# A change to a kernel

A Trainium2 kernel in raw Bass. Each change is traced through the code before it is run; then its result is given, and at the end why.

## The inputs

From the reference program:

~~~python
kernel_name = 'mk_vit_tower_d2_tok_img1024_r4_2260fc'
~~~

The reference program's inputs, by name, type and shape:

~~~text
x: float32 [64, 3, 96, 96]
L0_tok_ln1_w: float32 [768]
L0_tok_W: float32 [256, 768]
L0_tok_ln2_w: float32 [256]
L0_attn_w_qkv: float32 [256, 3072]
L0_attn_reattn_w: float32 [16, 16]
L0_attn_ln_gamma: float32 [16]
L0_attn_ln_beta: float32 [16]
L0_attn_w_out: float32 [1024, 256]
L0_attn_b_out: float32 [256]
L0_ffn_W_in: float32 [2040, 256]
L0_ffn_b_in: float32 [2040]
L0_ffn_W_out: float32 [256, 2040]
L1_attn_w_in: float32 [768, 256]
L1_attn_b_in: float32 [768]
L1_attn_w_out: float32 [256, 256]
L1_attn_b_out: float32 [256]
L1_ffn_gate_w: float32 [256, 16]
L1_ffn_gate_b: float32 [16]
L1_ffn_w1: float32 [16, 256, 352]
L1_ffn_b1: float32 [16, 352]
L1_ffn_w3: float32 [16, 256, 352]
L1_ffn_b3: float32 [16, 352]
L1_ffn_w2: float32 [16, 352, 256]
L1_ffn_b2: float32 [16, 256]
L1_ffn_sw1: float32 [256, 704]
L1_ffn_sb1: float32 [704]
L1_ffn_sw3: float32 [256, 704]
L1_ffn_sb3: float32 [704]
L1_ffn_sw2: float32 [704, 256]
L1_ffn_sb2: float32 [256]
~~~

## The kernel

This version passes the check below. Parts that the changes do not touch are left out, as marked.

~~~python
from contextlib import ExitStack
import numpy as np
import concourse.bass as bass
from concourse import mybir
F32 = mybir.dt.float32
BF16 = mybir.dt.bfloat16
I32 = mybir.dt.int32
U32 = mybir.dt.uint32
ALU = mybir.AluOpType
ACT = mybir.ActivationFunctionType
X = mybir.AxisListType.X
B, L, D = 64, 36, 256
T = B * L
PD = 768
KP = PD // 128
IB = 8
NB = B // IB
TB = IB * L
TT = 96
NT = TB // TT
PAIRS = IB // 2
PT = 2 * L
SLOT = 64
SP2 = SLOT + L
DC = D // 128
H = 16
# ... lines 27 to 30 left out
NG = (L + IG - 1) // IG
LAST = L - (NG - 1) * IG
TREES, NODES = 8, 256
FC = TREES * 2
E_, INTER = 16, 352
SH = 704
SC = (SH + 127) // 128
IC = (INTER + 127) // 128
SLOTS = T * 2
# ... lines 40 to 45 stand in the diff
        out[name] = (at, width)
        at += width
    return out, at
COLS, CW = layout([("ident", 128), ("ones", 128), ("pair", PT), ("own", 2), ("query", IG),
# ... lines 50 to 54 left out
        at, w = COLS[name]
# ... lines 56 to 68 left out
    put("iota", np.tile(np.arange(E_), (128, 1)))
# ... lines 70 to 88 left out
def program(nc, dram, out_dram):
    ctx = ExitStack()
    with ctx:
        def sb(name, shape, dt=F32):
            return ctx.enter_context(nc.sbuf_tensor(name, shape, dt))
        def semaphore(name):
# ... lines 95 to 97 left out
        slot_x = nc.dram_tensor("slot_x", [TILES * 128, D], F32, kind="Internal").ap()
# ... lines 99 to 105 stand in the diff
        def C(name, parts=128):
            at, w = COLS[name]
            return const[0:parts, at:at + w]
        phase1(nc, dram, bank, oh, gate, rank, load, const, C, spill_h, spill_x, slot_x, semaphore)
        phase2(nc, dram, out_dram, bank, oh, gate, rank, load, const, C, spill_h, spill_x, slot_x, slot_y, semaphore)
def wait_apart(eng, sem, value, passed):
    eng.wait_ge(sem, value)
    eng.sem_inc(passed, 1)
class Signal:
    def __init__(self, sem, per, start=0):
        self.sem, self.per, self.start = sem, per, start
    def at(self, rnd, k):
        return rnd * self.per + (self.start + k)
def phase1(nc, dram, bank, oh, gate, rank, load, const, C, spill_h, spill_x, slot_x, semaphore):
    ctx = ExitStack()
    with ctx:
        def sb(name, shape, dt=F32):
            return ctx.enter_context(nc.sbuf_tensor(name, shape, dt))
        def sig(name, per=1, start=0):
            return Signal(semaphore(name), per, start)
# ... lines 126 to 135 left out
        w_gate = sb("w_gate", [128, DC, E_])
        b_gate = sb("b_gate", [TT, E_])
# ... lines 138 to 156 left out
        patch = sb("patch", [TT, NT, PD])
# ... lines 158 to 162 left out
        hM = sb("hM", [TT, NT, D])
        xA = sb("xA", [TT, NT, D])
        xTA = sb("xTA", [128, DC, TB])
# ... lines 166 to 178 left out
        stB = sb("stB", [TT, NT, 6])
        stH = sb("stH", [TT, NT, 6])
        mvH = sb("mvH", [TT, NT, 2])
        rsH = sb("rsH", [TT, 2, NT])
        mvB = sb("mvB", [TT, NT, 2])
        rsB = sb("rsB", [TT, 2, NT])
        hB = sb("hB", [TT, NT, D])
        xB = sb("xB", [TT, NT, D])
        xTB = sb("xTB", [128, DC, TB])
# ... lines 188 to 199 left out
        e1 = soft[0:SP2, :].rearrange("q (h l) -> q h l", h=H)
# ... lines 201 to 213 stand in the diff
        dve_passed = semaphore("dve_passed")
# ... lines 215 to 220 left out
        patch_turned = sig("patch_turned", KP)
# ... lines 222 to 231 left out
        xH_ready = sig("xH_ready", NT)
# ... lines 233 to 235 left out
        qk_ready = sig("qk_ready", 2 * QC)
# ... lines 237 to 243 stand in the diff
        sc_turned = sig("sc_turned", PAIRS)
        sm_steps = sig("sm_steps", 5 * PAIRS)
        exp_done = sig("exp_done", PAIRS)
        mixed = sig("mixed", PAIRS)
# ... lines 248 to 250 left out
        att_ready = sig("att_ready", 2 * PAIRS)
        av_done = sig("av_done", 2 * PAIRS)
        av_ready = sig("av_ready", 2 * PAIRS)
        out0_done = sig("out0_done", 2)
        out0_T = sig("out0_T", 2)
        out0_turned = sig("out0_turned", 1)
# ... lines 257 to 263 stand in the diff
        xB_turned = sig("xB_turned", 3)
        xTB_ready = sig("xTB_ready", 2 * 3)
# ... lines 266 to 282 left out
        r1_turned = sig("r1_turned", PAIRS)
        o1_ready = sig("o1_ready", PAIRS)
        sh_done = sig("sh_done", 2 * SC)
        sh_tanh = sig("sh_tanh", SC)
# ... lines 287 to 300 stand in the diff
            (w_in1[:, :, :], dram["w_in1"]), (w_out1[:, :, :], dram["w_out1"]), (w_sh1[:, :, :], dram["w_sh1"]),
            (w_sh3[:, :, :], dram["w_sh3"]), (w_sh2[:, :, :], dram["w_sh2"]), (w_gate[:, :, :], dram["w_gate"]),
            (b_gate[:, :], dram["b_gate"].partition_broadcast(TT)), (g_ln1[:, :], dram["g_ln1"]),
# ... lines 304 to 308 left out
            (wx[:, :], dram["wx"]),
# ... lines 310 to 337 stand in the diff
                sp.dma_start(dst, src).then_inc(weights_in, 16)
            sp.wait_ge(made, 1)
            for t in range(TILES):
# ... lines 341 to 347 stand in the diff
                    sp.dma_start(spill_x[bass.ds(r * TB, TB), :].rearrange("(j p) d -> p j d", p=TT),
                                 xB[:, :, :]).then_inc(spilled_x.sem, 16)
                if s == "shN":
                    sp.wait_ge(hB_ready.sem, hB_ready.at(r, 3 * NT))
                    sp.dma_start(spill_h[bass.ds(r * TB, TB), :].rearrange("(j p) d -> p j d", p=TT),
                                 hout).then_inc(spilled_h.sem, 16)
# ... lines 354 to 358 left out
        def _(pool):
# ... lines 360 to 366 left out
            def steps(s, r):
                if s == "patch":
                    wait_apart(pool, patch_stats.sem, patch_stats.at(r, 3 * NT), pool_passed)
                    inverse_root(rsA[:, 1, :], rsA[:, 0, :], mvA[:, :, 1], patch_rstd, r, 0, 1e-5)
# ... lines 371 to 377 stand in the diff
                    p = int(s[1:])
                    wait_apart(pool, mixvar.sem, mixvar.at(r, p + 1), pool_passed)
                    nc.gpsimd.tensor_scalar(var[:, 1, :], var[:, 0, :], 1.0 / H, 1e-3,
                                            ALU.mult, ALU.add).then_inc(mix_rstd.sem, 1)
                    pool.wait_ge(mix_rstd.sem, mix_rstd.at(r, 3 * p + 1))
                    nc.gpsimd.tensor_tensor(var[:, 2, :], var[:, 1, :], minus[0:PT, 0:L], ALU.pow).then_inc(mix_rstd.sem, 1)
                    pool.wait_ge(mix_rstd.sem, mix_rstd.at(r, 3 * p + 2))
                    nc.gpsimd.tensor_tensor(own[:, :, :], var[:, 2, :].unsqueeze(1).to_broadcast([PT, 2, L]),
                                            C("own", PT).unsqueeze(2).to_broadcast([PT, 2, L]),
                                            ALU.mult).then_inc(mix_rstd.sem, 1)
                for g, name in enumerate(["outN", "leafN", "o1N"]):
                    if s == name:
                        st, rs, mv, done, k = (statsH, rsH, mvH, rstdH, 0) if g == 0 else (statsB, rsB, mvB, rstdB, g - 1)
                        wait_apart(pool, st.sem, st.at(r, 2 * NT * (k + 1)), pool_passed)
                        inverse_root(rs[:, 1, :], rs[:, 0, :], mv[:, :, 1], done, r, 2 * k, 1e-5)
            rounds(pool, steps)
        @block.scalar
        def _(act):
            def copy(dst, src, sem, **kw):
# ... lines 397 to 406 stand in the diff
                    if bias is None:
                        copy(yTB[:, m, :], bank[5 + m][:, 0:TB], projB_T)
                    else:
                        copy(yTB[:, m, :], bank[5 + m][:, 0:TB], projB_T, bias=bias[:, m:m + 1])
            def steps(s, r):
# ... lines 412 to 447 left out
                if s[0] == "z" and s != f"z{FC}":
# ... lines 449 to 452 left out
                    copy(zb[:, c % 2, :], bank[5 + c % 2][:, 0:TB], z_half, scale=0.5, bias=b_tree2[:, c:c + 1])
                    act.wait_ge(z_half.sem, z_half.at(r, c + 1))
                    nc.scalar.activation(th[:, c % 2, :], zb[:, c % 2, :], ACT.Tanh).then_inc(z_tanh.sem, 1)
# ... lines 456 to 462 stand in the diff
                        copy(q1[:, c, :], bank[5 + c % 2][:, 0:TB], q1_ready, scale=0.25, bias=b_q1[:, c:c + 1])
                if s == "q1b":
# ... lines 465 to 473 left out
                if s[:2] == "s1":
                    p = int(s[3:])
                    act.wait_ge(sm1_steps.sem, sm1_steps.at(r, 8 * p + 4))
                    nc.scalar.activation(e1, e1, ACT.Exp).then_inc(exp1_done.sem, 1)
# ... lines 478 to 484 stand in the diff
                    act.wait_ge(sh_done.sem, sh_done.at(r, 2 * c + 1))
                    if c >= 2:
                        act.wait_ge(sh_up.sem, sh_up.at(r, c - 1))
                    else:
                        act.wait_ge(leaf_ready.sem, leaf_ready.at(r, FC))
# ... lines 490 to 499 stand in the diff
        @block.tensor
        def _(pe):
            def project(dst, weight, x, cols, chunks, sig_, rows=None):
                for k in range(chunks):
                    n = 128 if rows is None else min(128, rows - 128 * k)
                    last = nc.tensor.matmul(dst, weight[0:n, k, cols], x[0:n, k, :], start=k == 0, stop=k == chunks - 1)
                last.then_inc(sig_.sem, 1)
            def turn_out(yT, b0, turned):
                for j in range(NT):
                    for m in range(DC):
                        last = nc.tensor.transpose(bank[b0 + j // 2][0:TT, (j % 2) * D + m * 128:(j % 2) * D + (m + 1) * 128],
                                                   yT[:, m, j * TT:(j + 1) * TT], ident)
                last.then_inc(turned.sem, 1)
            def turn_back(x, b0, turned):
                for j in range(NT):
                    for m in range(DC):
                        last = nc.tensor.transpose(bank[b0 + m][:, j * TT:(j + 1) * TT],
                                                   x[:, j, m * 128:(m + 1) * 128], ident[0:TT, 0:TT])
                last.then_inc(turned.sem, 1)
# ... lines 519 to 526 left out
            def path(r, c):
# ... lines 528 to 530 left out
                nc.tensor.matmul(bank[7][:, 0:TB], toward[:, (c % 2) * 128:(c % 2 + 1) * 128], dec[:, :],
# ... lines 532 to 537 stand in the diff
                        if k >= 2:
                            pe.wait_ge(patch_T.sem, patch_T.at(r, k - 1))
                        for j in range(NT):
                            last = nc.tensor.transpose(bank[k % 2][:, j * TT:(j + 1) * TT],
                                                       patch[:, j, k * 128:(k + 1) * 128], ident[0:TT, 0:TT])
                        last.then_inc(patch_turned.sem, 1)
# ... lines 544 to 560 left out
                if s == "vsum":
                    pe.wait_ge(xsum_ready.sem, xsum_ready.at(r, 1))
                    for c in range(QC):
                        for k in range(DC):
                            last = nc.tensor.matmul(bank[2][:, c * IB:(c + 1) * IB],
# ... lines 566 to 584 stand in the diff
                    for h in range(H):
                        row = slice(64 * (h % 2), 64 * (h % 2) + 64)
                        for m in range(2):
                            t = slice(p * PT + m * L, p * PT + (m + 1) * L)
                            last = nc.tensor.matmul(bank[h % 2][SLOT * m:SLOT * m + L, (h // 2) * L:(h // 2 + 1) * L],
                                                    qk[row, QC + h // 2, t], qk[row, h // 2, t], start=True, stop=True)
                    last.then_inc(sc_done.sem, 1)
                if s[0] == "T":
                    pe.wait_ge(sc_ready.sem, sc_ready.at(r, 2 * p + 2))
                    for c in range(NG):
                        w = IG if c < NG - 1 else LAST
                        last = nc.tensor.transpose(bank[2][0:H * w, c * SP2:(c + 1) * SP2],
                                                   sc[:, c * IG:c * IG + w, :].rearrange("q i h -> q (i h)"),
# ... lines 598 to 604 stand in the diff
                        dst = bank[3][0:PT, c * 128:(c + 1) * 128] if c < NG - 1 else bank[4][0:PT, 0:H * w]
                        mat = mix8[0:H * w, 0:w, :].rearrange("p i g -> p (i g)")
                        last = nc.tensor.matmul(dst, prob[0:H * w, c, :], mat, start=True, stop=True)
# ... lines 608 to 617 stand in the diff
                if s == "outP":
                    pe.wait_ge(av_ready.sem, av_ready.at(r, 2 * PAIRS))
                    for m in range(DC):
                        project(bank[m][:, 0:TB], w_out0, wide, slice(m * 128, (m + 1) * 128), QC, out0_done)
                if s == "outT":
# ... lines 623 to 636 stand in the diff
                    if c:
                        path(r, c - 1)
                if s == f"z{FC}":
                    path(r, FC - 1)
                if s == "leafP0":
                    pe.wait_ge(leaf_ready.sem, leaf_ready.at(r, FC))
# ... lines 643 to 690 left out
                if s[:2] == "sh" and s[2:].isdigit():
# ... lines 692 to 695 left out
                    else:
                        pe.wait_ge(xTB_ready.sem, xTB_ready.at(r, 6))
                    project(bank[5][0:n, 0:TB], w_sh1, xTB, slice(c * 128, c * 128 + n), DC, sh_done)
# ... lines 699 to 716 stand in the diff
                        project(bank[5 + m][:, 0:TB], w_sh2, up, slice(m * 128, (m + 1) * 128), SC, projB, rows=SH)
                if s == "shT":
# ... lines 719 to 721 left out
        def _(dve):
# ... lines 723 to 748 left out
            def stats(src, st, mv, j, sig_, r, k):
                v.bn_stats(st, src).then_inc(sig_.sem, 1)
                wait_apart(dve, sig_.sem, sig_.at(r, k + 1), dve_passed)
                v.bn_aggr(mv[:, j, :], st).then_inc(sig_.sem, 1)
            def norm(dst, src, mv, rs, j, sig_):
                v.tensor_scalar(dst, src, mv[:, j, 0:1], rs[:, 1, j:j + 1], ALU.subtract, ALU.mult).then_inc(sig_.sem, 1)
            def add(r, dst, old, base, turned, tk, sem):
                dve.wait_ge(turned.sem, turned.at(r, tk))
# ... lines 757 to 766 stand in the diff
                    norm(x[:, j, :], src[:, j, :], mv, rs, j, x_ready)
            def steps(s, r):
                if s == "patch":
# ... lines 770 to 779 left out
                if s == "ln2":
                    dve.wait_ge(emb_turned.sem, emb_turned.at(r, 1))
                    dve.wait_ge(patch_norm.sem, patch_norm.at(r, NT))
# ... lines 783 to 788 stand in the diff
                    for j in range(NT):
                        norm(hA[:, j, :], bank[j // 2][0:TT, (j % 2) * D:(j % 2 + 1) * D], mvA, rsA, j, emb_steps)
                    for j in range(NT):
                        dve.wait_ge(emb_steps.sem, emb_steps.at(r, j + 1))
                        v.tensor_tensor(hA[:, j, :], hA[:, j, :], g_ln2[:, :], ALU.mult).then_inc(emb_steps.sem, 1)
                    for j in range(NT):
                        dve.wait_ge(emb_steps.sem, emb_steps.at(r, NT + j + 1))
                        v.tensor_tensor(hA[:, j, :], hA[:, j, :], pos[:, j, :], ALU.add).then_inc(emb_steps.sem, 1)
# ... lines 797 to 802 stand in the diff
                        norm(xA[:, j, :], hA[:, j, :], mvA, rsA, j, xA_ready)
                if s == "qk0":
                    dve.wait_ge(xTA_ready.sem, xTA_ready.at(r, 2))
                    v.tensor_reduce(xsum[:, :, :], xTA[:, :, :].rearrange("p c (m l) -> p c m l", m=IB), X,
                                    ALU.add).then_inc(xsum_ready.sem, 1)
                if s == "vsum":
# ... lines 809 to 820 stand in the diff
                    dve.wait_ge(sc_turned.sem, sc_turned.at(r, p + 1))
# ... lines 822 to 825 left out
                    v.tensor_reduce(pmax[:, 0], view, X, ALU.max).then_inc(sm_steps.sem, 1)
# ... lines 827 to 832 left out
                    v.reciprocal(pmax[:, 2], pmax[:, 1]).then_inc(sm_steps.sem, 1)
                    dve.wait_ge(sm_steps.sem, sm_steps.at(r, k + 4))
                    v.tensor_tensor(pv, pv, pmax[:, 2].unsqueeze(3).to_broadcast([128, NG, 2, L]),
                                    ALU.mult).then_inc(sm_steps.sem, 1)
# ... lines 837 to 842 stand in the diff
                        src = bank[3 + part][0:PT, 0:n * H].rearrange("q (i g) -> q g i", g=H)
                        v.tensor_tensor(att[:, :, :, i0:i1], src.unsqueeze(2).to_broadcast([PT, H, 2, n]),
                                        own[:, :, i0:i1].unsqueeze(1).to_broadcast([PT, H, 2, n]),
                                        ALU.mult).then_inc(att_ready.sem, 1)
                if s[0] == "W":
                    for half in range(2):
# ... lines 849 to 859 stand in the diff
                        e = c - 1
# ... lines 861 to 870 left out
                    if c < FC:
# ... lines 872 to 875 left out
                        v.scalar_tensor_tensor(zb[:, c % 2, :], th[:, c % 2, :], 1.0, zb[:, c % 2, :],
# ... lines 877 to 884 stand in the diff
                    for b in range(2):
                        src = bank[5 + b][0:SP2, 0:8 * L].rearrange("q (h l) -> q h l", l=L)
                        v.tensor_reduce(m1[:, 0, 8 * b:8 * b + 8], src, X, ALU.max).then_inc(sm1_steps.sem, 1)
                    dve.wait_ge(sm1_steps.sem, sm1_steps.at(r, 8 * p + 2))
                    for b in range(2):
                        src = bank[5 + b][0:SP2, 0:8 * L].rearrange("q (h l) -> q h l", l=L)
# ... lines 891 to 893 left out
                if s[:2] == "r1":
# ... lines 895 to 900 left out
                    for b in range(2):
                        bb = slice(8 * b, 8 * b + 8)
                        dst = r1[:, :, :].rearrange("q (c b a) d -> q b c a d", c=2, b=2)[:, b]
                        v.tensor_tensor(dst, m1[:, 1, bb].rearrange("q (c a) -> q c a", c=2).unsqueeze(3).to_broadcast([SP2, 2, 4, 16]),
                                        m1[:, 2, bb].rearrange("q (c a) -> q c a", c=2).unsqueeze(3).to_broadcast([SP2, 2, 4, 16]),
                                        ALU.mult).then_inc(sm1_steps.sem, 1)
                    dve.wait_ge(r1_turned.sem, r1_turned.at(r, p + 1))
                    dve.wait_ge(v1_ready.sem, v1_ready.at(r, 2))
                    tok = slice(p * PT, (p + 1) * PT)
                    v.tensor_tensor(o1[:, :, tok], v1[:, :, tok], bank[7][:, 0:2 * PT].rearrange("q (c t) -> q c t", c=DC),
# ... lines 911 to 917 stand in the diff
                    dve.wait_ge(sh_half.sem, sh_half.at(r, c + 1))
                    dve.wait_ge(sh_tanh.sem, sh_tanh.at(r, c + 1))
                    v.scalar_tensor_tensor(zb[0:nn, c % 2, :], th[0:nn, c % 2, :], 1.0, zb[0:nn, c % 2, :],
                                           ALU.add, ALU.mult).then_inc(sh_silu.sem, 1)
                    dve.wait_ge(sh_silu.sem, sh_silu.at(r, c + 1))
                    dve.wait_ge(sh_done.sem, sh_done.at(r, 2 * c + 2))
                    if c == SC - 1:
# ... lines 925 to 980 stand in the diff
    with ctx:
        def sb(name, shape, dt=F32):
            return ctx.enter_context(nc.sbuf_tensor(name, shape, dt))
# ... lines 984 to 987 left out
        back = sb("back", [TT, 2 * GT, D])
# ... lines 989 to 1047 left out
        turned = bank[0][:, 0:D]
# ... lines 1049 to 1093 left out
            nc.tensor.matmul(bank[0][0:E_, 0:128], load[:, :], C("ones", TT), start=True, stop=True).then_inc(counted, 1)
# ... lines 1095 to 1153 left out
        def _(dve):
# ... lines 1155 to 1204 left out
            for g in range(GT):
                if g % 4 == 0:
                    dve.wait_ge(gathered[g // 4], 16 * 8)
# ... lines 1208 to 1214 stand in the diff
    from concourse.bass_utils import run_bass_kernel_spmd
# ... lines 1216 to 1232 left out
    sh2 = np.zeros((SC * 128, D), f)
# ... lines 1234 to 1266 left out
~~~

## The check

Each version is built for the chip and then run in the instruction-level simulator with its race detector on. The run must end, and the outputs must be finite and agree with the reference within bounds. A version can fail by a data race, a semaphore race, a deadlock, NaN or inf, wrong values, a read of memory that it has not written, or a refusal by the build. The simulator fills memory that was never written with NaN and refuses most reads of bytes that still belong to an earlier tile. The race detector takes semaphore waits and drains, with what follows from them, as order. Queue order serves between TensorE's matmuls and transposes, except in the row-tile case below; on another engine it does not order a compute instruction's write after an earlier compute instruction's read, whatever the distance. It also counts as data races, when nothing orders them, two engines on one PSUM bank and 32-partition quadrant, reads included; two matmuls from different row tiles of one tiling mode into one bank and quadrant; and two Pool instructions in which different Q7 cores both read or both write the same 16 partitions, the cores being counted from each operand's start partition. A wait on an engine's compute instruction covers its earlier compute instructions. Most reads of SBUF or PSUM bytes last written under another tensor's name are refused, padding included.

## Change 1, to the kernel above

~~~diff
--- before.py
+++ after.py
@@ -40,6 +40,8 @@
 TILES = (SLOTS + E_ * 127) // 128
 GT = T // TT
 SETUP = 27
+LOOKED_UP = 2 * NT + 7
+RT_STEPS = LOOKED_UP + 7
 def layout(parts):
     at, out = 0, {}
     for name, width in parts:
@@ -99,7 +101,7 @@
         slot_y = nc.dram_tensor("slot_y", [TILES * 128, D], F32, kind="Internal").ap()
         bank = [ctx.enter_context(nc.psum_tensor(f"bank{i}", [128, 512], F32)) for i in range(8)]
         oh = sb("oh", [TT, 2, GT, E_])
-        gate = sb("gate", [TT, GT, 2])
+        gate = sb("gate", [TT, 2, GT])
         rank = sb("rank", [TT, 2, GT])
         load = sb("load", [TT, E_])
         const = sb("const", [128, CW])
@@ -201,13 +203,14 @@
         yTB = soft[:, :].rearrange("p (c t) -> p c t", c=DC)
         m1 = sb("m1", [SP2, 3, H])
         r1 = sb("r1", [SP2, H, 16])
-        lg = sb("lg", [TT, 2, E_])
-        top = sb("top", [TT, 8])
-        topi = sb("topi", [TT, 8], U32)
-        topf = sb("topf", [TT, 2])
-        gsum = sb("gsum", [TT, 4])
-        both = sb("both", [TT, E_])
-        rk = sb("rk", [TT, 2, E_])
+        lg = sb("lg", [TT, NT, E_])
+        ex = sb("ex", [TT, NT, E_])
+        top = sb("top", [TT, NT, 8])
+        topi = sb("topi", [TT, NT, 8], U32)
+        topf = sb("topf", [TT, NT, 2])
+        gsum = sb("gsum", [TT, 4, NT])
+        both = sb("both", [TT, NT, E_])
+        pick = r1[0:TT, :, :].rearrange("q h d -> q (h d)")[:, 0:2 * NT * E_].rearrange("q (b j e) -> q b j e", b=2, j=NT)
         zero = up[:, SC - 1, 0:D]
         weights_in = semaphore("weights_in")
         pe_passed = semaphore("pe_passed")
@@ -237,7 +240,7 @@
         xsum_ready = sig("xsum_ready", 1)
         vsum_done = sig("vsum_done", 1)
         vbias_ready = sig("vbias_ready", 1)
-        v_done = sig("v_done", PAIRS)
+        v_done = sig("v_done", 2 * PAIRS)
         v_ready = sig("v_ready", 2 * PAIRS)
         sc_done = sig("sc_done", PAIRS)
         sc_ready = sig("sc_ready", 2 * PAIRS)
@@ -257,7 +260,7 @@
         hM_ready = sig("hM_ready", NT)
         statsH = sig("statsH", 2 * NT)
         rstdH = sig("rstdH", 2)
-        hB_ready = sig("hB_ready", 3 * NT)
+        hB_ready = sig("hB_ready", 3 * NT, 1)
         statsB = sig("statsB", 2 * 2 * NT)
         rstdB = sig("rstdB", 2 * 2)
         xB_ready = sig("xB_ready", 2 * NT)
@@ -287,14 +290,14 @@
         sh_half = sig("sh_half", SC)
         sh_silu = sig("sh_silu", SC)
         sh_up = sig("sh_up", SC)
-        lg_done = sig("lg_done", NT)
-        rt_steps = sig("rt_steps", 14 * NT)
-        rt_exp = sig("rt_exp", NT)
-        rank_done = sig("rank_done", NT)
+        lg_done = sig("lg_done", 1)
+        rt_steps = sig("rt_steps", RT_STEPS)
+        rt_exp = sig("rt_exp", 1)
+        rank_done = sig("rank_done", 1)
         spilled_h = sig("spilled_h", 16, 16)
         spilled_x = sig("spilled_x", 16, 16)
         zeroed = semaphore("zeroed")
-        ranked = sig("ranked", 2 * NT)
+        ranked = sig("ranked", 4 + NT)
         loads = [
             (const[:, :], dram["const"]), (w_tok[:, :, :], dram["w_tok"]), (w_qkv[:, :, :], dram["w_qkv"]),
             (w_out0[:, :, :], dram["w_out0"]), (w_tree[:, :, :], dram["w_tree"]), (w_leaf[:, :, :], dram["w_leaf"]),
@@ -310,28 +313,35 @@
         ]
         WEIGHTS = 16 * len(loads)
         ident = C("ident")
-        A_STEPS = (["patch", "turnp", "embed", "turne", "ln2", "xA", "qk0", "qk1", "qk2", "qk3", "vsum", "S0", "V0", "T0"]
-                   + ["M0", "S1", "W0", "V1", "T1", "M1", "S2", "W1", "V2", "T2", "M2", "S3", "W2", "V3", "T3", "M3", "W3"]
-                   + ["outP", "outT", "outN", "outX"])
-        B_STEPS = ([f"z{c}" for c in range(FC + 1)] + ["leafP0", "leafP1", "leafT", "leafN", "leafX", "q1a", "q1b", "q1c"]
-                   + ["s1_0", "r1_0", "s1_1", "r1_1", "s1_2", "r1_2", "s1_3", "r1_3", "o1P", "o1T", "o1N", "o1X"]
-                   + [f"sh{c}" for c in range(SC)] + ["rt0", "rt1", "rt2", "shP", "shT", "shN"])
-        MIXED = """patch turnp embed z0 z1 turne z2 z3 z4 ln2 z5 z6 z7 z8 xA z9 z10 qk0 z11 qk1 z12 qk2 z13 z14 qk3 z15 vsum
-            z16 S0 V0 T0 leafP0 M0 S1 leafP1 leafT W0 V1 T1 leafN M1 S2 leafX q1a q1b q1c W1 V2 T2 s1_0 M2 S3 r1_0 s1_1
-            W2 V3 T3 r1_1 s1_2 M3 r1_2 s1_3 W3 r1_3 outP o1P o1T outT o1N outN o1X sh0 sh1 sh2 sh3 sh4 sh5 rt0 rt1 rt2
-            shP shT shN outX""".split()
+        A_STEPS = """turnp embed turne ln2 ln3 ln4 xA qk0 qk1 qk2 qk3 vsum S0 T0 V0 M0 S1 T1 N0 W0 M1 V1 S2 T2 N1 W1 M2
+            V2 S3 T3 N2 W2 M3 V3 N3 W3 outP outT outN outM outX""".split()
+        B_STEPS = ([f"z{c}" for c in range(FC + 1)] + """leafP0 leafP1 leafT leafN leafM leafX q1a q1b q1c s1_0 r1_0 s1_1
+            r1_1 s1_2 r1_2 s1_3 r1_3 o1P o1T o1N o1M o1X sh0 lg sh1 sh2 sh3 rk sh4 sh5 shP shT shN""".split())
+        MIXED = """turnp embed z0 z1 turne ln2 z2 z3 z4 ln3 z5 z6 ln4 z7 z8 xA z9 z10 qk0 z11 qk1 z12 qk2 z13 z14 qk3 z15 vsum
+            z16 S0 leafP0 T0 V0 leafP1 M0 leafT S1 leafN T1 N0 leafM leafX W0 M1 V1 q1a q1b q1c S2 T2 s1_0 N1 W1 M2 V2
+            r1_0 s1_1 S3 T3 r1_1 s1_2 N2 W2 M3 V3 r1_2 s1_3 r1_3 o1P o1T o1N N3 o1M W3 o1X outP sh0 outT lg outN sh1 sh2
+            outM sh3 rk patch sh4 sh5 outX shP shT shN""".split()
         assert [s for s in MIXED if s in A_STEPS] == A_STEPS and [s for s in MIXED if s in B_STEPS] == B_STEPS
         def rounds(eng, steps):
+            def both_threads(r, last):
+                for s in MIXED:
+                    if s != "patch":
+                        steps(s, r if s in A_STEPS else r - 1)
+                    elif not last:
+                        steps(s, r + 1)
+            steps("patch", 0)
             for s in A_STEPS:
                 steps(s, 0)
-            with eng.Fori(1, NB) as i:
-                for s in MIXED:
-                    steps(s, i if s in A_STEPS else i - 1)
+            steps("patch", 1)
+            with eng.Fori(1, NB - 1) as i:
+                both_threads(i, False)
+            both_threads(NB - 1, True)
             for s in B_STEPS:
                 steps(s, NB - 1)
         block = ctx.enter_context(nc.Block())
         @block.sync
         def _(sp):
+            sp.sem_inc(hB_ready.sem, 1)
             sp.sem_inc(spilled_h.sem, 16)
             sp.sem_inc(spilled_x.sem, 16)
             for dst, src in loads:
@@ -341,7 +351,8 @@
                 sp.dma_start(slot_x[t * 128:(t + 1) * 128, :], zero).then_inc(zeroed, 16)
             def steps(s, r):
                 if s == "patch":
-                    sp.wait_ge(patch_turned.sem, patch_turned.at(r, 0))
+                    if not isinstance(r, int) or r:
+                        sp.wait_ge(patch_turned.sem, patch_turned.at(r - 1, KP))
                     sp.dma_start(patch[:, :, :], dram["patches"][bass.ds(r * TT, TT), :, :]).then_inc(patch_in.sem, 16)
                 if s == "o1X":
                     sp.wait_ge(xB_ready.sem, xB_ready.at(r, 2 * NT))
@@ -371,7 +382,7 @@
                 if s == "ln2":
                     wait_apart(pool, emb_stats.sem, emb_stats.at(r, 2 * NT), pool_passed)
                     inverse_root(rsA[:, 1, :], rsA[:, 0, :], mvA[:, :, 1], emb_rstd, r, 0, 1e-5)
-                if s == "ln2":
+                if s == "ln3":
                     wait_apart(pool, statsA.sem, statsA.at(r, 2 * NT), pool_passed)
                     inverse_root(rsA[:, 1, :], rsA[:, 0, :], mvA[:, :, 1], rstdA, r, 0, 1e-5)
                 if s[0] == "M":
@@ -397,10 +408,10 @@
                 nc.scalar.activation(dst, src, ACT.Identity, **kw).then_inc(sem.sem, 1)
             act.wait_ge(weights_in, WEIGHTS)
             act.wait_ge(made, SETUP)
-            def turn_in(xT, turned, ready, r, k):
+            def turn_in(xT, turned, ready, r, k, base=0):
                 act.wait_ge(turned.sem, turned.at(r, k + 1))
                 for m in range(DC):
-                    copy(xT[:, m, :], bank[(0 if xT is xTA else 5) + m][:, 0:TB], ready)
+                    copy(xT[:, m, :], bank[base + m][:, 0:TB], ready)
             def glueB(r, g, bias):
                 for m in range(DC):
                     act.wait_ge(projB.sem, projB.at(r, 2 * g + m + 1))
@@ -456,7 +467,7 @@
                 if s == "leafP1":
                     glueB(r, 0, None)
                 if s == "leafX":
-                    turn_in(xTB, xB_turned, xTB_ready, r, 1)
+                    turn_in(xTB, xB_turned, xTB_ready, r, 1, 5)
                 if s == "q1a":
                     for c in (0, 1):
                         act.wait_ge(qkv1_done.sem, qkv1_done.at(r, c + 1))
@@ -478,7 +489,7 @@
                 if s == "o1P":
                     glueB(r, 1, b_out1)
                 if s == "o1X":
-                    turn_in(xTB, xB_turned, xTB_ready, r, 2)
+                    turn_in(xTB, xB_turned, xTB_ready, r, 2, 5)
                 if s[:2] == "sh" and s[2:].isdigit():
                     c = int(s[2:])
                     n = min(128, SH - 128 * c)
@@ -490,10 +501,9 @@
                     copy(zb[0:n, c % 2, :], bank[5][0:n, 0:TB], sh_half, scale=0.5, bias=b_sh12[0:n, c:c + 1])
                     act.wait_ge(sh_half.sem, sh_half.at(r, c + 1))
                     nc.scalar.activation(th[0:n, c % 2, :], zb[0:n, c % 2, :], ACT.Tanh).then_inc(sh_tanh.sem, 1)
-                if s[:2] == "rt":
-                    j = int(s[2:])
-                    act.wait_ge(rt_steps.sem, rt_steps.at(r, 14 * j + 3))
-                    nc.scalar.activation(lg[:, 1, :], lg[:, 1, :], ACT.Exp).then_inc(rt_exp.sem, 1)
+                if s == "lg":
+                    act.wait_ge(rt_steps.sem, rt_steps.at(r, NT + 2))
+                    nc.scalar.activation(ex[:, :, :], ex[:, :, :], ACT.Exp).then_inc(rt_exp.sem, 1)
                 if s == "shP":
                     glueB(r, 2, b_sh2)
             rounds(act, steps)
@@ -532,6 +542,8 @@
                                  start=True, stop=True).then_inc(path_done.sem, 1)
             def steps(s, r):
                 if s == "turnp":
+                    if not isinstance(r, int) or r:
+                        pe.wait_ge(xTB_ready.sem, xTB_ready.at(r - 1, 2))
                     for j in range(NT):
                         pe.wait_ge(patch_norm.sem, patch_norm.at(r, j + 1))
                     for k in range(KP):
@@ -566,19 +578,21 @@
                                                     w_qkv[:, k, 2 * INNER + c * 128:2 * INNER + (c + 1) * 128],
                                                     xsum[:, k, :], start=k == 0, stop=k == DC - 1)
                     last.then_inc(vsum_done.sem, 1)
-                p = int(s[1:]) if s[0] in "SVTMW" else 0
+                p = int(s[1:]) if s[0] in "SVTMNW" else 0
                 if s[0] == "V":
-                    if p:
-                        pe.wait_ge(av_ready.sem, av_ready.at(r, 2 * p))
                     for n in range(2):
+                        if p:
+                            pe.wait_ge(av_ready.sem, av_ready.at(r, 2 * (p - 1) + n + 1))
+                        else:
+                            pe.wait_ge(sc_ready.sem, sc_ready.at(r, n + 1))
                         for k in range(DC):
-                            last = nc.tensor.matmul(bank[3 + n][0:PT, :], xTA[:, k, p * PT:(p + 1) * PT],
+                            last = nc.tensor.matmul(bank[n][0:PT, :], xTA[:, k, p * PT:(p + 1) * PT],
                                                     w_qkv[:, k, 2 * INNER + 512 * n:2 * INNER + 512 * (n + 1)],
                                                     start=k == 0, stop=k == DC - 1)
-                    last.then_inc(v_done.sem, 1)
+                        last.then_inc(v_done.sem, 1)
                 if s[0] == "S":
                     if p:
-                        wait_apart(pe, sc_ready.sem, sc_ready.at(r, 2 * p), pe_passed)
+                        wait_apart(pe, v_ready.sem, v_ready.at(r, 2 * p), pe_passed)
                     else:
                         pe.wait_ge(vbias_ready.sem, vbias_ready.at(r, 1))
                         wait_apart(pe, qk_ready.sem, qk_ready.at(r, 2 * QC), pe_passed)
@@ -598,7 +612,8 @@
                                                    ident[0:SP2, 0:SP2])
                     last.then_inc(sc_turned.sem, 1)
                 if s[0] == "M":
-                    pe.wait_ge(v_ready.sem, v_ready.at(r, 2 * p + 2))
+                    if p:
+                        pe.wait_ge(att_ready.sem, att_ready.at(r, 2 * p))
                     pe.wait_ge(sm_steps.sem, sm_steps.at(r, 5 * p + 5))
                     for c in range(NG):
                         w = IG if c < NG - 1 else LAST
@@ -608,10 +623,12 @@
                     last.then_inc(mixed.sem, 1)
                 if s[0] == "W":
                     pe.wait_ge(att_ready.sem, att_ready.at(r, 2 * p + 2))
+                    pe.wait_ge(v_ready.sem, v_ready.at(r, 2 * p + 2))
+                    pe.wait_ge(sc_ready.sem, sc_ready.at(r, min(2 * p + 4, 2 * PAIRS)))
                     for half in range(2):
                         for g in range(8 * half, 8 * half + 8):
                             at = (g // 2 - 4 * half) * PT
-                            last = nc.tensor.matmul(bank[3 + half][64 * (g % 2):64 * (g % 2) + 64, at:at + PT],
+                            last = nc.tensor.matmul(bank[half][64 * (g % 2):64 * (g % 2) + 64, at:at + PT],
                                                     val[:, g * DH:(g + 1) * DH],
                                                     att[:, g, :, :].rearrange("q m i -> q (m i)"), start=True, stop=True)
                         last.then_inc(av_done.sem, 1)
@@ -623,14 +640,13 @@
                     pe.wait_ge(out0_T.sem, out0_T.at(r, 2))
                     turn_out(yTA, 0, out0_turned)
                 if s == "outX":
-                    if not isinstance(r, int):
-                        pe.wait_ge(hB_ready.sem, hB_ready.at(r - 1, 3 * NT))
                     pe.wait_ge(xH_ready.sem, xH_ready.at(r, NT))
-                    turn_back(xA, 5, xB_turned)
+                    turn_back(xA, 0, xB_turned)
                 if s[0] == "z" and s != f"z{FC}":
                     c = int(s[1:])
                     if c == 0:
                         pe.wait_ge(xTB_ready.sem, xTB_ready.at(r, 2))
+                        pe.wait_ge(hB_ready.sem, hB_ready.at(r, 0))
                     if c >= 2:
                         pe.wait_ge(z_half.sem, z_half.at(r, c - 1))
                     project(bank[5 + c % 2][:, 0:TB], w_tree, xTB, slice(c * 128, (c + 1) * 128), DC, z_done)
@@ -699,18 +715,21 @@
                     if c:
                         pe.wait_ge(sh_up.sem, sh_up.at(r, c))
                     project(bank[6][0:n, 0:TB], w_sh3, xTB, slice(c * 128, c * 128 + n), DC, sh_done)
-                if s[:2] == "rt":
-                    j = int(s[2:])
-                    if j:
-                        pe.wait_ge(rt_steps.sem, rt_steps.at(r, 14 * j))
-                    for k in range(DC):
-                        last = nc.tensor.matmul(bank[7][0:TT, 0:E_], xTB[:, k, j * TT:(j + 1) * TT], w_gate[:, k, :],
-                                                start=k == 0, stop=k == DC - 1)
+                if s == "lg":
+                    for j in range(NT):
+                        for k in range(DC):
+                            last = nc.tensor.matmul(bank[7][0:TT, j * E_:(j + 1) * E_], xTB[:, k, j * TT:(j + 1) * TT],
+                                                    w_gate[:, k, :], start=k == 0, stop=k == DC - 1)
                     last.then_inc(lg_done.sem, 1)
-                    pe.wait_ge(rt_steps.sem, rt_steps.at(r, 14 * j + 9))
-                    nc.tensor.matmul(bank[7][0:TT, 64:64 + E_], C("below", TT), both[:, :], start=True, stop=False)
-                    nc.tensor.matmul(bank[7][0:TT, 64:64 + E_], C("ones", TT)[:, 0:TT], load[:, :],
-                                     start=False, stop=True).then_inc(rank_done.sem, 1)
+                if s == "rk":
+                    pe.wait_ge(rt_steps.sem, rt_steps.at(r, LOOKED_UP))
+                    for j in range(NT):
+                        dst = bank[7][0:TT, 64 + j * E_:64 + (j + 1) * E_]
+                        nc.tensor.matmul(dst, C("below", TT), both[:, j, :], start=True, stop=False)
+                        for e in range(j):
+                            nc.tensor.matmul(dst, C("ones", TT)[:, 0:TT], both[:, e, :], start=False, stop=False)
+                        last = nc.tensor.matmul(dst, C("ones", TT)[:, 0:TT], load[:, :], start=False, stop=True)
+                    last.then_inc(rank_done.sem, 1)
                 if s == "shP":
                     pe.wait_ge(sh_up.sem, sh_up.at(r, SC))
                     for m in range(DC):
@@ -757,10 +776,11 @@
                 for j in range(NT):
                     v.tensor_tensor(dst[:, j, :], bank[base + j // 2][0:TT, (j % 2) * D:(j % 2 + 1) * D],
                                     old[:, j, :], ALU.add).then_inc(sem.sem, 1)
-            def normed(r, k, x, x_ready, src, ready, st, mv, rs, stats_, rstd):
+            def measured(r, k, src, ready, st, mv, stats_):
                 for j in range(NT):
                     dve.wait_ge(ready.sem, ready.at(r, NT * k + j + 1))
                     stats(src[:, j, :], st[:, j, :], mv, j, stats_, r, 2 * (NT * k + j))
+            def normed(r, k, x, x_ready, src, mv, rs, stats_, rstd):
                 dve.wait_ge(stats_.sem, stats_.at(r, 2 * NT * (k + 1)))
                 dve.wait_ge(rstd.sem, rstd.at(r, 2 * (k + 1)))
                 for j in range(NT):
@@ -783,6 +803,7 @@
                     for j in range(NT):
                         src = bank[j // 2][0:TT, (j % 2) * D:(j % 2 + 1) * D]
                         stats(src, stA[:, j, 0:6], mvA, j, emb_stats, r, 2 * j)
+                if s == "ln3":
                     dve.wait_ge(emb_stats.sem, emb_stats.at(r, 2 * NT))
                     dve.wait_ge(emb_rstd.sem, emb_rstd.at(r, 2))
                     pos = C("pos", TT).rearrange("p (j d) -> p j d", j=NT)
@@ -797,6 +818,7 @@
                     for j in range(NT):
                         dve.wait_ge(emb_steps.sem, emb_steps.at(r, 2 * NT + j + 1))
                         stats(hA[:, j, :], stA[:, j, 0:6], mvA, j, statsA, r, 2 * j)
+                if s == "ln4":
                     dve.wait_ge(statsA.sem, statsA.at(r, 2 * NT))
                     dve.wait_ge(rstdA.sem, rstdA.at(r, 2))
                     for j in range(NT):
@@ -809,12 +831,12 @@
                     dve.wait_ge(vsum_done.sem, vsum_done.at(r, 1))
                     v.tensor_tensor(vbias[:, :, :], bank[2][:, 0:QC * IB].rearrange("p (c m) -> p c m", c=QC),
                                     b_head[:, :].unsqueeze(2).to_broadcast([128, QC, IB]), ALU.mult).then_inc(vbias_ready.sem, 1)
-                p = int(s[1:]) if s[0] in "SVTMW" else 0
+                p = int(s[1:]) if s[0] in "SVTMNW" else 0
                 if s[0] == "V":
-                    dve.wait_ge(v_done.sem, v_done.at(r, p + 1))
                     for e in range(2):
+                        dve.wait_ge(v_done.sem, v_done.at(r, 2 * p + e + 1))
                         v.tensor_tensor(val[:, 512 * e:512 * (e + 1)].rearrange("q (h d) -> q h d", h=8),
-                                        bank[3 + e][0:PT, :].rearrange("q (h d) -> q h d", h=8),
+                                        bank[e][0:PT, :].rearrange("q (h d) -> q h d", h=8),
                                         g_head[:, 8 * e:8 * e + 8].unsqueeze(2).to_broadcast([PT, 8, DH]),
                                         ALU.mult).then_inc(v_ready.sem, 1)
                 if s[0] == "T":
@@ -837,6 +859,7 @@
                 if s[0] == "M":
                     dve.wait_ge(squared.sem, squared.at(r, 2 * p + 2))
                     v.tensor_reduce(var[:, 0, :], sq[:, :, :], X, ALU.add).then_inc(mixvar.sem, 1)
+                if s[0] == "N":
                     dve.wait_ge(mix_rstd.sem, mix_rstd.at(r, 3 * p + 3))
                     for part, (i0, i1) in enumerate(((0, 32), (32, L))):
                         n = i1 - i0
@@ -849,11 +872,13 @@
                         dve.wait_ge(av_done.sem, av_done.at(r, 2 * p + half + 1))
                         bias = vbias[:, 4 * half:4 * half + 4, 2 * p:2 * p + 2].unsqueeze(3).to_broadcast([128, 4, 2, L])
                         v.tensor_tensor(wide[:, 4 * half:4 * half + 4, p * PT:(p + 1) * PT].rearrange("q c (m l) -> q c m l", m=2),
-                                        bank[3 + half][:, 0:4 * PT].rearrange("q (c m l) -> q c m l", c=4, m=2),
+                                        bank[half][:, 0:4 * PT].rearrange("q (c m l) -> q c m l", c=4, m=2),
                                         bias, ALU.add).then_inc(av_ready.sem, 1)
                 if s == "outN":
                     add(r, hM, hA, 0, out0_turned, 1, hM_ready)
-                    normed(r, 0, xA, xH_ready, hM, hM_ready, stH, mvH, rsH, statsH, rstdH)
+                    measured(r, 0, hM, hM_ready, stH, mvH, statsH)
+                if s == "outM":
+                    normed(r, 0, xA, xH_ready, hM, mvH, rsH, statsH, rstdH)
                 if s[0] == "z":
                     c = int(s[1:])
                     if c:
@@ -877,8 +902,10 @@
                                                ALU.add, ALU.mult).then_inc(z_silu.sem, 1)
                 if s == "leafN":
                     add(r, hB, hM, 5, projB_turned, 1, hB_ready)
+                    measured(r, 0, hB, hB_ready, stB, mvB, statsB)
+                if s == "leafM":
                     dve.wait_ge(spilled_x.sem, spilled_x.at(r, 0))
-                    normed(r, 0, xB, xB_ready, hB, hB_ready, stB, mvB, rsB, statsB, rstdB)
+                    normed(r, 0, xB, xB_ready, hB, mvB, rsB, statsB, rstdB)
                 if s[:2] == "s1":
                     p = int(s[3:])
                     dve.wait_ge(sc1_done.sem, sc1_done.at(r, p + 1))
@@ -911,7 +938,9 @@
                                     ALU.mult).then_inc(o1_ready.sem, 1)
                 if s == "o1N":
                     add(r, hB, hB, 5, projB_turned, 2, hB_ready)
-                    normed(r, 1, xB, xB_ready, hB, hB_ready, stB, mvB, rsB, statsB, rstdB)
+                    measured(r, 1, hB, hB_ready, stB, mvB, statsB)
+                if s == "o1M":
+                    normed(r, 1, xB, xB_ready, hB, mvB, rsB, statsB, rstdB)
                 if s[:2] == "sh" and s[2:].isdigit():
                     c = int(s[2:])
                     nn = min(128, SH - 128 * c)
@@ -925,56 +954,70 @@
                         dve.wait_ge(zeroed, 16 * TILES)
                     v.scalar_tensor_tensor(up[0:nn, c, :], bank[6][0:nn, 0:TB], b_sh3[0:nn, c:c + 1], zb[0:nn, c % 2, :],
                                            ALU.add, ALU.mult).then_inc(sh_up.sem, 1)
-                if s[:2] == "rt":
-                    route(r, int(s[2:]))
+                if s == "lg":
+                    gates(r)
+                if s == "rk":
+                    ranks(r)
                 if s == "shN":
                     add(r, hout, hB, 5, projB_turned, 3, hB_ready)
             def two_images(full):
                 return bass.AP(full.tensor, full.offset, [list(full.ap[0]), list(full.ap[1]), [SLOT, 2], [1, L]])
-            def route(r, j):
-                k = 14 * j
+            def gates(r):
                 at = [0]
                 def do(ins):
                     at[0] += 1
                     ins.then_inc(rt_steps.sem, 1)
                 def own_wait():
-                    dve.wait_ge(rt_steps.sem, rt_steps.at(r, k + at[0]))
-                g = r * NT + j
-                dve.wait_ge(lg_done.sem, lg_done.at(r, j + 1))
-                do(v.tensor_tensor(lg[:, 0, :], bank[7][0:TT, 0:E_], b_gate[:, :], ALU.add))
-                wait_apart(dve, rt_steps.sem, rt_steps.at(r, k + at[0]), dve_passed)
-                do(v.max(top[:, :], lg[:, 0, :]))
+                    dve.wait_ge(rt_steps.sem, rt_steps.at(r, at[0]))
+                g = bass.ds(r * NT, NT)
+                tile_by_expert = [TT, NT, E_]
+                dve.wait_ge(lg_done.sem, lg_done.at(r, 1))
+                do(v.tensor_tensor(lg[:, :, :], bank[7][0:TT, 0:NT * E_].rearrange("q (j e) -> q j e", j=NT),
+                                   b_gate[:, :].unsqueeze(1).to_broadcast(tile_by_expert), ALU.add))
+                wait_apart(dve, rt_steps.sem, rt_steps.at(r, at[0]), dve_passed)
+                for j in range(NT):
+                    do(v.max(top[:, j, :], lg[:, j, :]))
                 own_wait()
-                do(v.tensor_scalar(lg[:, 1, :], lg[:, 0, :], top[:, 0:1], None, ALU.subtract))
-                do(v.max_index(topi[:, :], top[:, :], lg[:, 0, :]))
+                do(v.tensor_tensor(ex[:, :, :], lg[:, :, :], top[:, :, 0:1].to_broadcast(tile_by_expert), ALU.subtract))
+                assert at[0] == NT + 2
+                for j in range(NT):
+                    do(v.max_index(topi[:, j, :], top[:, j, :], lg[:, j, :]))
                 own_wait()
-                do(v.tensor_copy(topf[:, :], topi[:, 0:2]))
+                do(v.tensor_copy(topf[:, :, :], topi[:, :, 0:2]))
                 own_wait()
                 for e in range(2):
-                    do(v.tensor_scalar(oh[:, e, bass.ds(g, 1), :].rearrange("q a e -> q (a e)"), C("iota", TT), topf[:, e:e + 1], None, ALU.is_equal))
-                dve.wait_ge(rt_exp.sem, rt_exp.at(r, j + 1))
-                do(v.tensor_reduce(gsum[:, 0:1], lg[:, 1, :], X, ALU.add))
+                    do(v.tensor_tensor(oh[:, e, g, :], C("iota", TT).unsqueeze(1).to_broadcast(tile_by_expert),
+                                       topf[:, :, e:e + 1].to_broadcast(tile_by_expert), ALU.is_equal))
                 own_wait()
-                do(v.tensor_tensor(both[:, :], oh[:, 0, bass.ds(g, 1), :].rearrange("q a e -> q (a e)"),
-                                   oh[:, 1, bass.ds(g, 1), :].rearrange("q a e -> q (a e)"), ALU.add))
-                assert at[0] == 9
-                do(v.reciprocal(gsum[:, 1:2], gsum[:, 0:1]))
+                do(v.tensor_tensor(both[:, :, :], oh[:, 0, g, :], oh[:, 1, g, :], ALU.add))
+                dve.wait_ge(rt_exp.sem, rt_exp.at(r, 1))
+                do(v.tensor_reduce(gsum[:, 0, :], ex[:, :, :], X, ALU.add))
                 own_wait()
-                do(v.tensor_tensor(rk[:, :, :], oh[:, :, bass.ds(g, 1), :].rearrange("q b a e -> q b (a e)"),
-                                   lg[:, 1, :].unsqueeze(1).to_broadcast([TT, 2, E_]), ALU.mult))
+                assert at[0] == LOOKED_UP
+                do(v.reciprocal(gsum[:, 1, :], gsum[:, 0, :]))
+                for e in range(2):
+                    do(v.tensor_tensor(pick[:, e, :, :], oh[:, e, g, :], ex[:, :, :], ALU.mult))
                 own_wait()
-                do(v.tensor_reduce(gsum[:, 2:4], rk[:, :, :], X, ALU.add))
+                for e in range(2):
+                    do(v.tensor_reduce(gsum[:, 2 + e, :], pick[:, e, :, :], X, ALU.add))
                 own_wait()
-                do(v.tensor_scalar(gate[:, bass.ds(g, 1), :].rearrange("q a b -> q (a b)"), gsum[:, 2:4], gsum[:, 1:2], None, ALU.mult))
-                dve.wait_ge(rank_done.sem, rank_done.at(r, j + 1))
-                do(v.tensor_tensor(rk[:, :, :], oh[:, :, bass.ds(g, 1), :].rearrange("q b a e -> q b (a e)"),
-                                   bank[7][0:TT, 64:64 + E_].unsqueeze(1).to_broadcast([TT, 2, E_]), ALU.mult))
-                own_wait()
-                assert at[0] == 14
-                v.tensor_reduce(rank[:, :, bass.ds(g, 1)].rearrange("q b a -> q (b a)"), rk[:, :, :], X,
-                                ALU.add).then_inc(ranked.sem, 1)
-                v.tensor_tensor(load[:, :], load[:, :], both[:, :], ALU.add).then_inc(ranked.sem, 1)
-                dve.wait_ge(ranked.sem, ranked.at(r, 2 * j + 2))
+                for e in range(2):
+                    do(v.tensor_tensor(gate[:, e, g], gsum[:, 2 + e, :], gsum[:, 1, :], ALU.mult))
+                assert at[0] == RT_STEPS
+            def ranks(r):
+                g = bass.ds(r * NT, NT)
+                dve.wait_ge(rank_done.sem, rank_done.at(r, 1))
+                dve.wait_ge(rt_steps.sem, rt_steps.at(r, RT_STEPS))
+                for e in range(2):
+                    v.tensor_tensor(pick[:, e, :, :], oh[:, e, g, :],
+                                    bank[7][0:TT, 64:64 + NT * E_].rearrange("q (j e) -> q j e", j=NT),
+                                    ALU.mult).then_inc(ranked.sem, 1)
+                for j in range(NT):
+                    dve.wait_ge(ranked.sem, ranked.at(r, 2 + j))
+                    v.tensor_tensor(load[:, :], load[:, :], both[:, j, :], ALU.add).then_inc(ranked.sem, 1)
+                dve.wait_ge(ranked.sem, ranked.at(r, 2 + NT))
+                for e in range(2):
+                    v.tensor_reduce(rank[:, e, g], pick[:, e, :, :], X, ALU.add).then_inc(ranked.sem, 1)
             rounds(dve, steps)
 def phase2(nc, dram, out_dram, bank, oh, gate, rank, load, const, C, spill_h, spill_x, slot_x, slot_y, semaphore):
     ctx = ExitStack()
@@ -1208,7 +1251,7 @@
                 for e in range(2):
                     if e:
                         dve.wait_ge(added, 2 * g + 1)
-                    v.scalar_tensor_tensor(h[:, g, :], back[:, e * GT + g, :], gate[:, g, e:e + 1], h[:, g, :],
+                    v.scalar_tensor_tensor(h[:, g, :], back[:, e * GT + g, :], gate[:, e, g:g + 1], h[:, g, :],
                                            ALU.mult, ALU.add).then_inc(added, 1)
 def kernel(**inputs):
     import concourse.bacc as bacc
~~~

### Trace

1. The hunks, in order:
- Constants `LOOKED_UP` = 2·3+7 = 13 and `RT_STEPS` = 20.
- `gate` becomes [96, 2, 24].
- Router buffers become per round; `ex` is new; `rk` becomes `pick`, a view of `r1`.
- `v_done` now has 8 per round; `hB_ready` starts at 1; `lg_done`, `rt_steps`, `rt_exp`, `rank_done`, `ranked` become 1, 20, 1, 1, 7 per round.
- Step lists are reordered, with `patch` one round ahead; SP adds 1 to `hB_ready` and waits on round r-1's `patch_turned`.
- Pool's second root moves to `ln3`; `turn_in` takes a base; ACT gets one router Exp.
- PE: `turnp` waits on `xTB_ready`; V and W move to banks 0/1; `outX` moves to banks 0/1; z0 waits on `hB_ready`; `lg` and `rk` use bank 7.
- DVE: norms are split in two; `N` is split from `M`; `gates` and `ranks` are new. Phase 2 reads `gate[:, e, g:g+1]`.

2. Step order. The A subsequence of MIXED is turnp embed turne ln2 ln3 ln4 xA qk0-3 vsum S0 T0 V0 M0 S1 T1 N0 W0 M1 V1 ... N3 W3 outP outT outN outM outX, equal to A_STEPS. The B subsequence also matches, with `sh3 rk sh4 sh5`. The assert holds. `patch` runs for 0, then 1, then i+1 = 2..7 for i = 1..6, and is skipped for round 7. That is eight patches, and `bass.ds(r * TT, TT)` stays in range.

3. Patch ahead of time. Does the DMA overwrite a patch still being transposed? SP waits `patch_turned.at(r - 1, KP)`, that is 6r, so every transpose of round r-1 is done. Are `mvA` and `rsA` still live? Patch(r+1) follows ln4(r) on DVE. DVE waited on `rstdA` there, so Pool's read of `mvA` is over; Pool writes `rsA` only after `patch_stats`, which covers ln4's norms. In ln2 Pool waits on `emb_stats`, after DVE's patch norms. Closed by those waits.

4. Banks 0/1 in attention, PE order S0 T0 V0 M0 S1 T1 W0 M1 V1 S2. S0 fills both banks. T0 waits for `sc_ready` 2 before V0 overwrites them, so the split of the two increments does not matter. S1 waits for `v_ready` 2; W0 waits for `sc_ready` min(4, 8) = 4; V1 half n waits for `av_ready` n+1; S2 waits for `v_ready` 4. The last trip: W3 waits for `sc_ready` 8 and `v_ready` 8, and `outP` waits for `av_ready` 8. Each reader has ended before the next writer. S uses two row tiles, but each waits for the reader of the previous matmuls in its bank, which also orders those matmuls.

5. Banks 2, 3 and 4. M1 overwrites 3/4 after `att_ready.at(r, 2)`, which follows N0's reads, and DVE's M0 had waited for `squared` 2. Next round's M0 has no such wait, but `sm_steps` 5 of the new round covers all earlier DVE work, N3 included. T1 overwrites bank 2 after M0 on the PE queue, and M0 waited for `sm_steps` 5, the end of T0's softmax. The same holds for T2 after M1 and T3 after M2.

6. Buffers. `val`: DVE's V1 waits for `v_done` 3, whose matmul follows W0 on PE. `att`: N1 follows DVE's W0, which waited for both `av_done` values. `own`: Pool's M1 waits for `mixvar` 2, issued by DVE after N0. `prob`: DVE's T1 waits for `sc_turned` 2, after PE's M0. `var`: N0 waits for Pool's three steps before M1 writes. No open access remains.

7. Could the split order hang? DVE runs T0 V0 M0 T1 N0 W0 M1 V1. M0 needs PE's M0, which needs only T0. T1 needs PE's S1, which needs V0. W0 on PE needs N0, T1 being past. M1 needs `att_ready` 2 and `sm_steps` 10, both earlier. V1 needs W0. At the end N3 comes after o1N on DVE; PE's W3 comes after o1M and waits only on that. No cycle forms.

8. `outX` on banks 0/1. `xH_ready` covers outN's reads of those banks. The ACT line for `outX` is left out; the new default base 0 fits it, while leafX and o1X pass 5. `xB_turned` goes 3(i-1)+2, +3, then 3i+1, in MIXED order. ACT overwrites `xTB` after that PE increment, which follows sh5 and lg on PE. The next `turnp` waits for `xTB_ready.at(r - 1, 2)`, so banks 0/1 are read out.

9. `hB_ready`. at(r, k) = 9r+1+k. z0 of round 0 waits for 1, which SP alone can supply: DVE's first increment follows `projB_turned`, hence PE's z0. DVE's waits 2, 3, 4 are then unambiguous. z0 of round 1 waits for 10, after shN's reads of banks 5/6. This replaces the removed wait in `outX`.

10. `gates` count: sum 1, max 4, subtract 5 (the assert says NT+2 = 5), max_index 8, copy 9, two compares 11, both 12, exp sum 13 = `LOOKED_UP`, reciprocal 14, pick 16, sums 18, gate 20. ACT waits for 5 and touches only `ex`, while max_index reads `lg` and `top`. `rt_exp` precedes the reduction. Each read after write has an own wait between. Operands are at most three-dimensional, one in PSUM, all starting at partition 0; broadcasts are inputs only.

11. `pick` in `r1`. It is the same tensor name, 96 of 256 columns. r1_3 waited for `r1_turned`, so PE's read is over before `gates` writes. `ranks` waits for 20 before rewriting. Does the next r1_0 overwrite before the final reductions read? No wait is on `ranked` 7, yet sh4 follows and waits on its own `sh_silu`, which covers earlier DVE instructions.

12. Bank 7 and `load`. `rk` writes columns 64:112 after `rt_steps` 13, past DVE's read of 0:48. Groups run one after another, so `start=True` clears bits of finished groups only, and the Trainium skill's PSUM page says their data stays. Rank j gets below·both_j, the earlier tiles' totals and `load`. DVE adds to `load` after `rank_done`, in steps 2, 3, 4 of `ranked`. PE's next read waits on a later DVE count. Next, path reads `dec`; its waiting lines (528 to 530) are left out.

13. Split norms. `leafN` adds and measures and Pool's root runs in the same step; `leafM` waits for `statsB` 6 and `rstdB` 2. `mvB`/`rsB` are not rewritten between, and H has its own set. `xB` still has the `spilled_x` wait. Where `hout` lies is left out.

14. Space: 64+192+64+64+16+32+128-128 = 432 bytes of growth, small. The `gate` index matches in writer and shown phase 2 reader.

15. The riskiest new access is V and W sharing banks 0/1 with S; it closes with `pe.wait_ge(sc_ready.sem, sc_ready.at(r, min(2 * p + 4, 2 * PAIRS)))` and the `v_ready`/`av_ready` waits. No fault was found; what is left is aliasing in lines left out. The forecast is a pass.

Verdict before the run: it passes the check (chance of passing: 85 in 100).

### Result

The version passed the check.

## Why change 1 passed

A near version failed with a data race:

~~~text
PsumBankConflict: PSUM bank conflict (core 0): PE WRITE(bank5) and the earlier DVE READ(bank5) both use PSUM bank 5, partitions 0-31, and nothing orders them: the earlier instruction is DVE instruction #376 and engine PE is only synchronized with DVE instructions through #374.
Prior Instruction I-5163 : DVE TensorTensor out=[dt.float32@big_set+2560:[[5760, 96], [1, 256]]] in=[dt.float32@bank5_set+256:[[512, 96], [1, 256]], dt.float32@hB_set+256:[[768, 96], [1, 256]]] op=AluOpType.add  update:S[hB_ready]++1
[cut]
~~~

From that version to this one:

~~~diff
--- before.py
+++ after.py
@@ -261,5 +261,5 @@
         statsH = sig("statsH", 2 * NT)
         rstdH = sig("rstdH", 2)
-        hB_ready = sig("hB_ready", 3 * NT)
+        hB_ready = sig("hB_ready", 3 * NT, 1)
         statsB = sig("statsB", 2 * 2 * NT)
         rstdB = sig("rstdB", 2 * 2)
@@ -342,4 +342,5 @@
         @block.sync
         def _(sp):
+            sp.sem_inc(hB_ready.sem, 1)
             sp.sem_inc(spilled_h.sem, 16)
             sp.sem_inc(spilled_x.sem, 16)
@@ -646,4 +647,5 @@
                     if c == 0:
                         pe.wait_ge(xTB_ready.sem, xTB_ready.at(r, 2))
+                        pe.wait_ge(hB_ready.sem, hB_ready.at(r, 0))
                     if c >= 2:
                         pe.wait_ge(z_half.sem, z_half.at(r, c - 1))
~~~

The easiest place to break is the hand-over of bank 5 between rounds. DVE's `shN` reads banks 5 and 6 in `add(r, hout, hB, 5, projB_turned, 3, hB_ready)`, and the next round's `z0` has PE project into bank 5 again. Before the change, `outX` carried `hB_ready.at(r - 1, 3 * NT)`, and it stood after `shN` and before the next `z0`. The change moves `outX` to banks 0/1, puts it before `shP` and drops that wait.

`pe.wait_ge(hB_ready.sem, hB_ready.at(r, 0))` in `z0` now gives the order. With nine increments per round and a start of 1, round 0 waits for 1, which `sp.sem_inc(hB_ready.sem, 1)` supplies; round 1 waits for 10, which is all three of round 0's `shN` adds.

The near version lacks exactly these lines. Its message names a DVE add with `bank5_set+256` and `hB_set` as inputs and another tensor as output, so the read is `shN` at j = 1: the adds of `leafN` and `o1N` write `hB` itself. The PE write is the next `z0`, since the wait added there removes the fault. DVE #376 was unordered because PE was synchronized only through #374. The deciding rule, from the check and the message, is that two engines on one PSUM bank and quadrant need an order; the PSUM page says such a collision is a real hardware error.

The trace in hindsight. The forecast was right. Step 9 decided it: it computed 9r+1+k, gave 1 for round 0 and 10 for round 1, and named `shN`'s reads of banks 5/6 and the wait removed from `outX`. Step 15 still ranked the sharing of banks 0/1 as riskiest, while the near version broke on bank 5.

Step 7 is false where it says W3 "waits only on that": PE's W3 waits for `att_ready` 8, `v_ready` 8 and `sc_ready` 8. All are supplied earlier, so no cycle follows. Step 12 miscounts `ranked`: the adds to `load` wait for 2, 3 and 4 and are themselves steps 3, 4 and 5, after the two products; they still follow `rank_done`, so its conclusion stands.

Steps 8, 12 and 13 met left-out lines: ACT's `outX`, the start of `path` and the place of `hout`. The pass settles them for the simulator. For bank 7, `z0`'s wait also covers the reads in `ranks`.

To carry over. When a reordering moves a step to other PSUM banks and drops its wait, find which later writer of the old banks relied on that wait, and check that this writer now waits for the last reader in every round.
